# A change to a kernel

A Trainium2 kernel in raw Bass for eight cores. Each change is traced through the code before it is run; then its result is given, and at the end why.

## The inputs

From the reference program:

~~~python
kernel_name = 'mk_seq_postln_d1_jaxref_2048_fbcebd'
def setup_inputs(seed: int = 0):
    np.random.seed(seed)
    _w = jnp.asarray
    def _L0_attn_setup():
        import jax, jax.numpy as jnp
        import numpy as np
        D_MODEL = 2048
        N_HEADS = 16
        HEAD_DIM = D_MODEL // N_HEADS
        NEG_BIG = -1e+30
        key = jax.random.key(seed)
        ks = jax.random.split(key, 9)
        B, T = (2, 2048)
        s_in = 1.0 / np.sqrt(D_MODEL)
        s_hd = 1.0 / np.sqrt(D_MODEL)
        return {'q_input': jax.random.normal(ks[0], (B, T, D_MODEL), dtype=jnp.float32), 'Wq': jax.random.normal(ks[1], (D_MODEL, D_MODEL), dtype=jnp.float32) * s_in, 'bq': jnp.zeros((D_MODEL,), dtype=jnp.float32), 'Wk': jax.random.normal(ks[2], (HEAD_DIM, D_MODEL), dtype=jnp.float32) * s_in, 'bk': jnp.zeros((HEAD_DIM,), dtype=jnp.float32), 'Wv': jax.random.normal(ks[3], (HEAD_DIM, D_MODEL), dtype=jnp.float32) * s_in, 'bv': jnp.zeros((HEAD_DIM,), dtype=jnp.float32), 'Wo': jax.random.normal(ks[4], (D_MODEL, D_MODEL), dtype=jnp.float32) * s_hd, 'bo': jnp.zeros((D_MODEL,), dtype=jnp.float32)}
    _L0_attn_in = _L0_attn_setup()
    def _L0_ffn_setup():
        import jax, jax.numpy as jnp
        import numpy as np
        B, S, D, H = (4, 2048, 2048, 8192)
        def fwht(x):
            orig_shape = x.shape
            n = orig_shape[-1]
            x = x.reshape(-1, n)
            h = 1
            while h < n:
                xb = x.reshape(-1, n // (2 * h), 2, h)
                a = xb[:, :, 0, :]
                b = xb[:, :, 1, :]
                x = jnp.stack([a + b, a - b], axis=2).reshape(-1, n)
                h *= 2
            scale = jnp.asarray(1.0 / np.sqrt(n), dtype=x.dtype)
            return (x * scale).reshape(orig_shape)
        key = jax.random.key(seed)
        kx, k1, k2, k3 = jax.random.split(key, 4)
        x = jax.random.normal(kx, (B, S, D), dtype=jnp.float32)
        W1 = jax.random.normal(k1, (H, D), dtype=jnp.float32) * (1.0 / np.sqrt(D))
        W2 = jax.random.normal(k2, (D, H), dtype=jnp.float32) * (1.0 / np.sqrt(H))
        W3 = jax.random.normal(k3, (H, D), dtype=jnp.float32) * (1.0 / np.sqrt(D))
        return {'x': x, 'W1': W1, 'W2': W2, 'W3': W3}
    _L0_ffn_in = _L0_ffn_setup()
    _d = {
        "L0_attn_q_input": _L0_attn_in["q_input"],
        "L0_attn_Wq": _L0_attn_in["Wq"],
        "L0_attn_bq": _L0_attn_in["bq"],
        "L0_attn_Wk": _L0_attn_in["Wk"],
        "L0_attn_bk": _L0_attn_in["bk"],
        "L0_attn_Wv": _L0_attn_in["Wv"],
        "L0_attn_bv": _L0_attn_in["bv"],
        "L0_attn_Wo": _L0_attn_in["Wo"],
        "L0_attn_bo": _L0_attn_in["bo"],
        "L0_ffn_W1": _L0_ffn_in["W1"],
        "L0_ffn_W2": _L0_ffn_in["W2"],
        "L0_ffn_W3": _L0_ffn_in["W3"],
    }
    _x0 = _d["L0_attn_q_input"]
    _d["L0_attn_q_input"] = jax.random.normal(jax.random.fold_in(jax.random.key(seed), 1), (2, 4096, 2048), dtype=_x0.dtype)
    del _x0
    return _d
~~~

## The kernel

This version passes the check below. Parts that the changes do not touch are left out, as marked.

~~~python
import contextlib
import numpy as np
import ml_dtypes
import concourse.bass as bass
import concourse.mybir as mybir
from concourse.alu_op_type import AluOpType as ALU
from concourse.bass_utils import run_bass_kernel_spmd
F32 = mybir.dt.float32
BF16 = mybir.dt.bfloat16
U8 = mybir.dt.uint8
AF = mybir.ActivationFunctionType
AX = mybir.AxisListType
B, T, D, HN, HD, HF = 2, 4096, 2048, 16, 128, 8192
DC = D // 128
J = 8
NG = 4
SC = float(1.0 / np.sqrt(128.0))
FW = float(1.0 / np.sqrt(8192.0))
NEG = -1.0e30
EPS_LN = 1.0e-5
def build_program():
    nc = bass.Bass("TRN2", target_bir_lowering=False)
    XBT = nc.dram_tensor("XBT", [D, T], BF16, kind="ExternalInput")
    XW = nc.dram_tensor("XW", [128, DC * 1536], BF16, kind="ExternalInput")
    XOWN = nc.dram_tensor("XOWN", [1024, D], F32, kind="ExternalInput")
    WQH = nc.dram_tensor("WQH", [12, 128, DC * 128], BF16, kind="ExternalInput")
    WKS = nc.dram_tensor("WKS", [128, DC * 128], BF16, kind="ExternalInput")
    WVS = nc.dram_tensor("WVS", [128, DC * 128], BF16, kind="ExternalInput")
    WOS = nc.dram_tensor("WOS", [4, 128, 16 * 512], BF16, kind="ExternalInput")
    W1S = nc.dram_tensor("W1S", [64, 128, DC * 128], BF16, kind="ExternalInput")
    W3S = nc.dram_tensor("W3S", [64, 128, DC * 128], BF16, kind="ExternalInput")
    W2S = nc.dram_tensor("W2S", [4, 32, 128, 1024], BF16, kind="ExternalInput")
    BQC = nc.dram_tensor("BQC", [128, 16], F32, kind="ExternalInput")
    BKC = nc.dram_tensor("BKC", [128, 1], F32, kind="ExternalInput")
    BVR = nc.dram_tensor("BVR", [128, 128], F32, kind="ExternalInput")
    BOR = nc.dram_tensor("BOR", [128, D], F32, kind="ExternalInput")
    CONSTI = nc.dram_tensor("CONSTI", [128, 384], BF16, kind="ExternalInput")
    MASKI = nc.dram_tensor("MASKI", [128, 128], F32, kind="ExternalInput")
    EPSI = nc.dram_tensor("EPSI", [128, 2], F32, kind="ExternalInput")
    OUT = nc.dram_tensor("OUT", [J, 128, D], F32, kind="ExternalOutput")
    HIDD = nc.dram_tensor("HIDD", [2, 128, 64, 512], BF16)
    stack = contextlib.ExitStack()
    with stack:
        ent = stack.enter_context
        def sem(name):
            return ent(nc.semaphore(name))
        GA = ent(nc.sbuf_tensor("GA", [128, 209920], U8))
        CB = ent(nc.sbuf_tensor("CB", [128, 384], BF16))
        BQ = ent(nc.sbuf_tensor("BQ", [128, 16], F32))
        BK = ent(nc.sbuf_tensor("BK", [128, 1], F32))
        BVB = ent(nc.sbuf_tensor("BVB", [128, 128], F32))
        RS = ent(nc.sbuf_tensor("RS", [128, 16], F32))
        LNS = ent(nc.sbuf_tensor("LNS", [128, 256], F32))
        EPSB = ent(nc.sbuf_tensor("EPSB", [128, 2], F32))
        PS = ent(nc.psum_tensor("PS", [128, 4096], F32))
        pb = [PS[:, i * 512:i * 512 + 512] for i in range(8)]
        dCB = sem("dCB")
        dMask = sem("dMask")
# ... lines 59 to 68 left out
        dR = [sem("dR%d" % i) for i in range(8)]
# ... lines 70 to 80 left out
        tQK = sem("tQK")
        tAV = sem("tAV")
# ... lines 83 to 87 left out
        tH = sem("tH")
        tS2 = sem("tS2")
        tW2 = sem("tW2")
        tDend = sem("tDend")
        vQ = sem("vQ")
        vV = sem("vV")
        vMask = sem("vMask")
        vInit = sem("vInit")
        vSum = sem("vSum")
        vRec = sem("vRec")
        vAN = sem("vAN")
        vAT = sem("vAT")
        vO = sem("vO")
        vBN = sem("vBN")
# ... lines 102 to 112 left out
        sQ = sem("sQ")
        sE = sem("sE")
        sLn = sem("sLn")
        sRs = sem("sRs")
        sXT = sem("sXT")
        sSil = sem("sSil")
        sHid = sem("sHid")
        sH2 = sem("sH2")
        sLn2 = sem("sLn2")
        sRs2 = sem("sRs2")
        sNM2 = sem("sNM2")
        pBO = sem("pBO")
        pNM = sem("pNM")
        block = ent(nc.Block())
        GB = GA.bitcast(BF16)
        GF = GA.bitcast(F32)
        def vb(off, n):
            return GB[:, off // 2: off // 2 + n]
        def vf(off, n):
            return GF[:, off // 4: off // 4 + n]
        O_R = 0
        O_WO = 65536
        O_B = 131072
        O_C = 163840
        O_KT = 163840
        O_VP = 172032
        O_MASK = 180736
        O_PB = 181248
        O_PD = 187392
        O_AN = 191488
        O_BO = 197632
        O_XTM = 205824
        O_E = 196608
        O_XTB = 0
        O_WK = 49152
        O_WQ = 57344
        O_XW = 81920
        R = vf(O_R, J * D)
        kT = vb(O_KT, 4096)
        VW = 136
        vP = vb(O_VP, 32 * VW)
        vP3 = vP.rearrange("p (s x) -> p s x", x=VW)
        maskP = vf(O_MASK, 128)
        pbuf = [vb(O_PB + i * 1024, 512) for i in range(6)]
        pdiag = [vb(O_PD + i * 1024, 512) for i in range(4)]
        attn = [vb(O_AN + i * 1024, 512) for i in range(2)]
        bo = vf(O_BO, 2048)
        x1tm = vb(O_XTM, 2048)
        qT4 = vb(O_B, DC * 1024).rearrange("p (k h x) -> p k h x", k=J, h=HN)
        attnT4 = qT4
        x1T4 = qT4
        woB = [vb(O_WO + i * 16384, 8192) for i in range(4)]
        hid = vb(O_WO, 64 * 512)
        wkB = vb(O_WK, 2048)
        wvB = vb(O_WK + 4096, 2048)
        xtb = [vb(O_XTB + i * 16384, 8192) for i in (1, 2, 0)]
        wqh = [vb(O_WQ + i * 4096, 2048) for i in range(6)]
        xw3 = vb(O_XW, DC * 1536).rearrange("p (c x) -> p c x", c=DC)
        w1b = [vb(O_C + i * 4096, 2048) for i in range(2)]
        w3b = [vb(O_C + 8192 + i * 4096, 2048) for i in range(2)]
        silu = [vf(O_C + 16384 + i * 2048, 512) for i in range(2)]
        hbuf = [vb(O_C + 20480 + i * 1024, 512) for i in range(2)]
# ... lines 175 to 179 left out
        NHIN = 20
        hin = [vb(o, 1024) for o in
               [O_E + i * 2048 for i in range(4)] + [O_B + 16384 + i * 2048 for i in range(8)]
               + [O_C + i * 2048 for i in range(8)]]
        IDN = CB[:, 0:128]
        H128 = CB[:, 128:256]
        H64x2 = CB[:, 256:384]
        NU = J * NG
        def n_exp(k, g):
            return NG * 4 * (k * (k + 1) // 2) + g * 4 * (k + 1)
        def n_full(k, g):
            return n_exp(k, g) - 4 * (k * NG + g)
        tiles = [(k, g, it) for k in range(J) for g in range(NG) for it in range(4 * (k + 1))]
        NT = len(tiles)
        def score_bank(n):
            return (0, 1, 7)[n % 3]
        def p_tile(k, g, it):
            if it < 4 * k:
                return pbuf[(n_full(k, g) + it) % 6]
            return pdiag[it - 4 * k]
        def cols(k, it):
            return slice(max(0, it - 4 * k) * 32, 128)
        def av_bank(u):
            return 2 + 2 * (u % 2)
        units = ([(0, 0), (1, 0), (0, 1), (1, 1)] + [(t, th) for t in range(2, 62) for th in range(2)]
                 + [(62, 0), (63, 0), (62, 1), (63, 1)])
        def g_bank(n):
            return (2, 4, 0, 6)[n % 4]
        def kv_at(blk, v, i):
            t = 1 + 7 * (blk - 6) + 3 * v
            return t + (3 * i // 64 if v else 3 * i // 16)
        def o_from(k):
            return 23 + 79 * k
        def o_at(k, i):
            if k == J - 2 and i >= 48:
                return NT
            return o_from(k) + (72 if k == J - 2 else 54) * i // 64 + i // 16
        def rstd_at(k):
            return o_from(k) + 61
        def norm_at(k):
            return o_from(k) + 64
        def xt_at(k, c4):
            return o_from(k) + 67 + 2 * c4
        def turn_at(u):
            return 3 if u < 2 * NG else 5
        def q_bank(h):
            return 2 * h if h < 4 else 2 * (h % 2)
        def k_bank(blk):
            return 6 if blk >= 6 else 4 + 2 * (blk % 2)
        def v_bank(blk):
            return 6 if blk >= 6 else 5 + 2 * (blk % 2)
        def row_stats(k):
            return LNS[:, k * 32:k * 32 + 32]
        def s2_bank(i):
            return (1, 0, 7, 6)[i % 4]
        def heads(t):
            return t.rearrange("p (h x) -> p h x", h=4)
        def tensor(e):
            def mm(out, lhsT, rhs, start, stop, tp=None):
                if tp is None:
                    return e.matmul(out, lhsT, rhs, start=start, stop=stop,
                                    skip_group_check=True)
                return e.matmul(out, lhsT, rhs, start=start, stop=stop,
                                skip_group_check=True, tile_position=tp)
            def q_mm(h, c, w):
                for th in range(2):
                    m = mm(pb[q_bank(h) + th][:], w, xw3[:, c, th * 512:th * 512 + 512],
                           c == 0, c == DC - 1)
                if c == DC - 1:
                    m.then_inc(tQ, 1)
            def q_head(h):
                e.wait_ge(dWQH[(h - 4) % 6], 16 * ((h - 4) // 6 + 1))
                e.wait_ge(sQ, h - 3 if h < 6 else h - 1)
                e.wait_ge(vQ, h - 3 if h < 6 else h - 1)
                for c in range(DC):
                    q_mm(h, c, wqh[(h - 4) % 6][:, c * 128:c * 128 + 128])
            def k_mm(blk, c):
                m = mm(pb[k_bank(blk)][:], wkB[:, c * 128:c * 128 + 128],
                       xtb[blk % 3][:, c * 512:c * 512 + 512], c == 0, c == DC - 1)
                if c == DC - 1:
                    m.then_inc(tK, 1)
            def v_mm(blk, i):
                kt, c = i // 16, i % 16
                m = mm(pb[v_bank(blk)][:, kt * 128:kt * 128 + 128],
                       xtb[blk % 3][:, c * 512 + kt * 128:c * 512 + kt * 128 + 128],
                       wvB[:, c * 128:c * 128 + 128], c == 0, c == DC - 1)
                if i == 63:
                    m.then_inc(tV, 1)
# ... lines 268 to 295 left out
            def turn(u):
                e.wait_ge(vAN, u + 1)
                for j in range(4):
                    m = mm(pb[av_bank(u)][:, j * 128:j * 128 + 128],
                           attn[u % 2][:, j * 128:j * 128 + 128], IDN, True, True)
                m.then_inc(tAT, 1)
            def av(k, g, it):
                u = k * NG + g
                nn = n_exp(k, g) + it
                if it == 0 and u >= 2:
                    e.wait_ge(vAT, u - 1)
                if it == 0 and g == 0:
                    e.wait_ge(vV, k + 1)
                e.wait_ge(sE, nn + 1)
                for j in range(4):
                    o = av_bank(u) * 512 + j * 256
                    m = mm(PS[:, o:o + 129], p_tile(k, g, it)[:, j * 128:j * 128 + 128],
                           vP3[:, it, 0:129], it == 0 and j % 2 == 0, it == 4 * k + 3)
                m.then_inc(tAV, 1)
            def o_mm(k, i, bank):
                oc, h = i // 16, i % 16
                if i == 0:
                    e.wait_ge(vAT, NG * (k + 1))
                if h == 0 and k == 0:
                    e.wait_ge(dWO[oc], 16)
                m = mm(pb[bank][:], attnT4[:, k, h, :],
                       woB[oc][:, h * 512:h * 512 + 512], h == 0, h == HN - 1)
                if h == HN - 1:
                    m.then_inc(tO, 1)
            def x1_turn(k, c4, bank):
                if c4 == 0:
                    e.wait_ge(vNM, k + 1)
                for ci in range(4):
                    c = c4 * 4 + ci
                    m = mm(pb[bank][:, ci * 128:ci * 128 + 128], x1tm[:, c * 128:c * 128 + 128], IDN,
                           True, True)
                m.then_inc(tXT, 1)
            def beside(nn):
                for blk in (6, 7):
                    for c in range(16):
# ... lines 336 to 348 left out
                for k in range(J - 1):
# ... lines 350 to 358 left out
                    for c4 in range(4):
                        if k < J - 2 and xt_at(k, c4) == nn:
                            if c4 == 0:
                                e.wait_ge(vO, 4 * k + 4)
                            else:
                                e.wait_ge(vXT, 4 * k + c4)
                            x1_turn(k, c4, 6)
            e.wait_ge(dCB, 16)
            e.wait_ge(vInit, 2)
            e.wait_ge(sQ, 16)
            e.wait_ge(vQ, 16)
            for k in range(J):
                for g in range(NG):
                    u = k * NG + g
                    for it in range(4 * (k + 1)):
                        nn = n_exp(k, g) + it
                        if g == 0 and it == 0:
                            e.wait_ge(sK, k + 1)
                        if nn == 2:
                            e.wait_ge(vV, 6)
                        if nn >= 3:
                            e.wait_ge(sE, nn - 2)
                        cs = cols(k, it)
                        mm(heads(pb[score_bank(nn)])[:, :, cs], kT[:, it * 128:it * 128 + 128],
                           qT4[:, k, 4 * g:4 * g + 4, cs], True, True).then_inc(tQK, 1)
                        if nn >= 2:
                            av(*tiles[nn - 2])
                        if it == turn_at(u) and u > 0:
                            turn(u - 1)
                        beside(nn)
            av(*tiles[NT - 2])
            av(*tiles[NT - 1])
            beside(NT)
            turn(NU - 1)
            for i in range(64):
# ... lines 394 to 399 left out
                o_mm(7, i, bank)
            def chain(n, w, bank):
                th = units[n][1]
                for c in range(DC):
                    m = mm(pb[bank][:], w[:, c * 128:c * 128 + 128],
                           x1T4[:, 4 * th:4 * th + 4, c, :], c == 0, c == DC - 1)
                return m
            def h128(n):
                e.wait_ge(vHM, n + 1)
                mm(pb[g_bank(n)][:], H128, hbuf[n % 2], True, True).then_inc(tH, 1)
            for n in range(128):
                tau, th = units[n]
# ... lines 412 to 417 left out
                else:
                    e.wait_ge(sHid, n - 3)
                e.wait_ge(dW1[tau % 2], 16 * (tau // 2 + 1))
                chain(n, w1b[tau % 2], g_bank(n)).then_inc(tG, 1)
                if n == 1:
                    e.wait_ge(vO, 32)
# ... lines 424 to 429 left out
                if n >= 4:
                    e.wait_ge(vHM, n - 3)
                e.wait_ge(dW3[tau % 2], 16 * (tau // 2 + 1))
                chain(n, w3b[tau % 2], g_bank(n) + 1).then_inc(tL, 1)
            def stage2(tg, m):
                i = 64 * tg + m
# ... lines 436 to 448 left out
                mm(pb[s2_bank(i)][:], H64x2, hin[i // 2 % NHIN][:, i % 2 * 512:i % 2 * 512 + 512],
                   True, True).then_inc(tS2, 1)
            def down(ps_, m, tt):
                tg, pair = ps_ // 4, 32 * ps_ + m // 2
                if ps_ % 4 == 0 and tt == 0:
                    i = 64 * tg + m
                    if i % 2 == 0:
                        e.wait_ge(sH2, i // 2 + 1)
                    else:
                        e.wait_ge(vH2, i // 2 + 1)
                e.wait_ge(dW2[pair % NW2], 16 * (pair // NW2 + 1))
                if m == 0 and ps_ > 0:
                    e.wait_ge(vD, 4 * (ps_ - 1) + tt + 1)
                o = (m % 2) * 512
                d = mm(pb[2 + tt][:], hid[:, m * 512 + tt * 128:m * 512 + tt * 128 + 128],
                       w2b[pair % NW2][:, o:o + 512], m == 0, m == 63)
                if tt == 3 and m % 2 == 1:
                    d.then_inc(tW2, 1)
                elif m == 63:
                    d.then_inc(tDend, 1)
# ... lines 469 to 498 left out
                    stage2(ps_ // 4, 63)
                for tt in range(4):
                    for m in range(64 - last, 64):
                        down(ps_, m, tt)
        def vector(e):
            e.memset(vP3[:, :, 128:129], 1.0).then_inc(vInit, 1)
            e.memset(vb(O_PD, 4 * 512), 0.0).then_inc(vInit, 1)
            def q_out(h):
                e.wait_ge(tQ, h + 1)
                e.tensor_scalar_add(qT4[:, 4:8, h, :], heads(pb[q_bank(h) + 1]),
                                    BQ[:, h:h + 1]).then_inc(vQ, 1)
            def v_out(blk):
                e.wait_ge(tV, blk + 1)
                e.tensor_add(vP3[:, 4 * blk:4 * blk + 4, 0:128], heads(pb[v_bank(blk)]),
                             BVB[:].unsqueeze(1).to_broadcast([128, 4, 128])).then_inc(vV, 1)
            e.wait_ge(dBQ, 16)
# ... lines 515 to 525 left out
            def divide(u):
                ps = PS[:, av_bank(u) * 512:av_bank(u) * 512 + 1024].rearrange("p (h x) -> p h x", h=4)
                rs = RS[:, (u % 2) * 8:(u % 2) * 8 + 4]
                rec = RS[:, (u % 2) * 8 + 4:(u % 2) * 8 + 8]
                e.wait_ge(tAV, n_exp(*divmod(u + 1, NG)))
                e.tensor_scalar_add(rs, ps[:, :, 128], 1e-30).then_inc(vSum, 1)
                e.wait_ge(vSum, u + 1)
                e.reciprocal(rec, rs).then_inc(vRec, 1)
                e.wait_ge(vRec, u + 1)
                if u >= 2:
                    e.wait_ge(tAT, u - 1)
                e.tensor_mul(heads(attn[u % 2]), ps[:, :, 0:128],
                             rec.unsqueeze(2).to_broadcast([128, 4, 128])).then_inc(vAN, 1)
            def turned(u):
                k, g = u // NG, u % NG
                e.wait_ge(tAT, u + 1)
                e.tensor_copy(attnT4[:, k, 4 * g:4 * g + 4, :],
                              heads(pb[av_bank(u)])).then_inc(vAT, 1)
            def o_out(k, oc, bank):
                r = R[:, k * 2048 + oc * 512:k * 2048 + oc * 512 + 512]
                st = row_stats(k)
                if oc == 0:
                    e.wait_ge(pBO, k + 1)
                e.wait_ge(tO, 4 * k + oc + 1)
                e.tensor_add(r, pb[bank][:], r).then_inc(vO, 1)
                e.wait_ge(vO, 4 * k + oc + 1)
                e.bn_stats(st[:, oc * 6:oc * 6 + 6], r).then_inc(vBN, 1)
                if oc == 3:
                    e.wait_ge(vBN, 4 * k + 4)
                    e.bn_aggr(st[:, 24:26], st[:, 0:24]).then_inc(vAggr, 1)
            def norm(k):
                st = row_stats(k)
                e.wait_ge(sRs, k + 1)
                e.wait_ge(tXT, 4 * k)
                e.tensor_scalar(x1tm, R[:, k * 2048:k * 2048 + 2048], st[:, 24:25], st[:, 27:28],
                                op0=ALU.subtract, op1=ALU.mult).then_inc(vNM, 1)
            def x1_turned(k, c4, bank):
                e.wait_ge(tXT, 4 * k + c4 + 1)
                e.tensor_copy(x1T4[:, k, c4 * 4:c4 * 4 + 4, :], heads(pb[bank])).then_inc(vXT, 1)
            def beside(nn):
                for blk in (6, 7):
                    if kv_at(blk, 1, 63) == nn:
                        v_out(blk)
                for k in range(J - 1):
                    for oc in range(4):
                        if o_at(k, 16 * oc + 15) == nn:
                            o_out(k, oc, 6)
                    if k < J - 2 and norm_at(k) == nn:
                        norm(k)
                    for c4 in range(4):
                        if k < J - 2 and xt_at(k, c4) == nn:
                            x1_turned(k, c4, 6)
            e.wait_ge(dMask, 16)
            mask3 = maskP.rearrange("p (h x) -> p h x", h=4)
            for k in range(J):
                for g in range(NG):
                    u = k * NG + g
                    for it in range(4 * (k + 1)):
                        nn = n_exp(k, g) + it
                        if it >= 4 * k:
                            q4 = it - 4 * k
                            e.wait_ge(tQK, nn + 1)
                            b = heads(pb[score_bank(nn)])[:, :, q4 * 32:q4 * 32 + 32]
                            e.tensor_add(b, b, mask3).then_inc(vMask, 1)
                        if it == 1 and u > 0:
                            divide(u - 1)
                        if it == turn_at(u) and u > 0:
                            turned(u - 1)
                        beside(nn)
            divide(NU - 1)
            turned(NU - 1)
            o_out(6, 3, 6)
            norm(6)
            for oc in range(3):
                o_out(7, oc, (0, 1, 7, 6)[oc])
# ... lines 601 to 604 left out
            for n in range(128):
# ... lines 606 to 611 left out
                e.wait_ge(tL, n + 1)
                e.tensor_mul(hbuf[n % 2], silu[n % 2], pb[g_bank(n) + 1][:]).then_inc(vHM, 1)
            def s2_out(i):
                m = i % 64
                e.wait_ge(tS2, i + 1)
                e.tensor_copy(hid[:, m * 512:m * 512 + 512], pb[s2_bank(i)][:]).then_inc(vH2, 1)
            def quarter(ps_, tt):
                k, dq = 4 * (ps_ // 4) + tt, ps_ % 4
                if tt < 3:
                    e.wait_ge(tDend, 3 * ps_ + tt + 1)
                else:
                    e.wait_ge(tW2, 32 * (ps_ + 1))
                r = R[:, k * 2048 + dq * 512:k * 2048 + dq * 512 + 512]
                e.wait_ge(pNM, k + 1)
                e.tensor_add(r, pb[2 + tt][:], r).then_inc(vD, 1)
                e.wait_ge(vD, 4 * ps_ + tt + 1)
                e.bn_stats(row_stats(k)[:, dq * 6:dq * 6 + 6], r).then_inc(vBN2, 1)
            def normalise(k):
                st = row_stats(k)
                x = R[:, k * 2048 + 1024:k * 2048 + 2048]
                e.wait_ge(vBN2, 16 * (k // 4) + 12 + k % 4 + 1)
                e.bn_aggr(st[:, 24:26], st[:, 0:24]).then_inc(vAggr2, 1)
                e.wait_ge(sRs2, k + 1)
                e.wait_ge(vAggr2, k + 1)
                e.tensor_scalar(st[:, 28:29], st[:, 24:25], st[:, 27:28], -1.0,
                                op0=ALU.mult, op1=ALU.mult).then_inc(vNB2, 1)
                e.tensor_scalar(x, x, st[:, 24:25], st[:, 27:28],
                                op0=ALU.subtract, op1=ALU.mult).then_inc(vNM2, 1)
            for i in range(1, 64, 2):
                s2_out(i)
# ... lines 642 to 654 left out
                    quarter(ps_, tt)
                    if ps_ == 7:
                        normalise(4 + tt)
        def scalar(e):
            def q_out(h):
                e.wait_ge(tQ, h + 1)
                e.activation(qT4[:, 0:4, h, :], heads(pb[q_bank(h)]), AF.Identity,
                             bias=BQ[:, h:h + 1]).then_inc(sQ, 1)
            def k_out(blk):
                e.wait_ge(tK, blk + 1)
                e.activation(kT[:, blk * 512:blk * 512 + 512], pb[k_bank(blk)][:], AF.Identity,
                             bias=BK[:]).then_inc(sK, 1)
            e.wait_ge(dBQ, 16)
# ... lines 668 to 672 left out
                q_out(7 + blk)
            q_out(11)
            k_out(4)
            for h in (12, 13, 14, 15):
                q_out(h)
            k_out(5)
            full = [n_exp(k, g) + it for k in range(J) for g in range(NG) for it in range(4 * k)]
            def full_at(f):
                return full[f]
            def rstd(k):
                st = row_stats(k)
                e.wait_ge(vAggr, k + 1)
                e.activation(st[:, 26:27], st[:, 25:26], AF.Ln, bias=EPSB[:, 1:2]).then_inc(sLn, 1)
                e.wait_ge(sLn, k + 1)
                e.activation(st[:, 27:28], st[:, 26:27], AF.Exp, scale=-0.5).then_inc(sRs, 1)
            def x1_turned(k, c4, bank):
                e.wait_ge(tXT, 4 * k + c4 + 1)
                e.copy(x1T4[:, k, c4 * 4:c4 * 4 + 4, :], heads(pb[bank])).then_inc(sXT, 1)
            nmask = 0
            e.wait_ge(vInit, 2)
            e.wait_ge(dEPS, 16)
            for k in range(J):
                for g in range(NG):
                    u = k * NG + g
                    for it in range(4 * (k + 1)):
                        nn = n_exp(k, g) + it
                        if it >= 4 * k:
                            nmask += 1
                            e.wait_ge(vMask, nmask)
                            if u >= 1:
                                e.wait_ge(tAV, n_exp(k, g) - 4 + it - 4 * k + 1)
                        else:
                            e.wait_ge(tQK, nn + 1)
                            f = n_full(k, g) + it
                            if f >= 6:
                                e.wait_ge(tAV, full_at(f - 6) + 1)
                        cs = cols(k, it)
                        e.activation(heads(p_tile(k, g, it))[:, :, cs],
                                     heads(pb[score_bank(nn)])[:, :, cs], AF.Exp,
                                     scale=SC).then_inc(sE, 1)
                        for blk in (6, 7):
                            if kv_at(blk, 0, 15) == nn:
                                k_out(blk)
                        for kn in range(J - 2):
                            if rstd_at(kn) == nn:
                                rstd(kn)
            rstd(6)
# ... lines 720 to 722 left out
            def hid_out(n):
                e.wait_ge(tH, n + 1)
                if n >= 4:
                    e.wait_ge(dHst[n % 4], 16 * (n // 4))
                e.activation(hst[n % 4], pb[g_bank(n)][:], AF.Identity, scale=FW).then_inc(sHid, 1)
            for n in range(128):
                e.wait_ge(tG, n + 1)
                if n >= 2:
                    e.wait_ge(vHM, n - 1)
                e.activation(silu[n % 2], pb[g_bank(n)][:], AF.Silu).then_inc(sSil, 1)
                if n == 1:
                    for c4 in (0, 2):
# ... lines 735 to 737 left out
            def s2_out(i):
                m = i % 64
                e.wait_ge(tS2, i + 1)
                e.copy(hid[:, m * 512:m * 512 + 512], pb[s2_bank(i)][:]).then_inc(sH2, 1)
            def normalise(k):
                st = row_stats(k)
                x = R[:, k * 2048:k * 2048 + 1024]
                e.wait_ge(vAggr2, k + 1)
                e.activation(st[:, 26:27], st[:, 25:26], AF.Ln, bias=EPSB[:, 1:2]).then_inc(sLn2, 1)
                e.wait_ge(sLn2, k + 1)
                e.activation(st[:, 27:28], st[:, 26:27], AF.Exp, scale=-0.5).then_inc(sRs2, 1)
                e.wait_ge(sRs2, k + 1)
                e.wait_ge(vNB2, k + 1)
                e.activation(x, x, AF.Identity, bias=st[:, 28:29],
                             scale=st[:, 27:28]).then_inc(sNM2, 1)
# ... lines 753 to 760 left out
        def gpsimd(e):
            e.dma_start(BQ[:], BQC[:]).then_inc(dBQ, 16)
            e.dma_start(BK[:], BKC[:]).then_inc(dBK, 16)
            e.dma_start(BVB[:], BVR[:]).then_inc(dBV, 16)
            e.dma_start(maskP, MASKI[:]).then_inc(dMask, 16)
            e.dma_start(EPSB[:], EPSI[:]).then_inc(dEPS, 16)
            e.dma_start(CB[:], CONSTI[:]).then_inc(dCB, 16)
            e.wait_ge(dXW[12], 16)
            for h in range(4, 16):
                if h >= 7:
                    e.wait_ge(tQ, h - 3)
                e.dma_start(wqh[(h - 4) % 6], WQH[h - 4]).then_inc(dWQH[(h - 4) % 6], 16)
            e.dma_start(bo, BOR[:]).then_inc(dBO, 16)
            e.wait_ge(dBO, 16)
            for k in range(J):
                r = R[:, k * 2048:k * 2048 + 2048]
                e.wait_ge(dR[k], 16)
                e.tensor_add(r, r, bo).then_inc(pBO, 1)
            def norm(k):
                st = row_stats(k)
                r = R[:, k * 2048:k * 2048 + 2048]
                e.wait_ge(vNM, k + 1)
                e.tensor_scalar(r, r, st[:, 24:25], st[:, 27:28],
                                op0=ALU.subtract, op1=ALU.mult).then_inc(pNM, 1)
            for k in range(6):
                norm(k)
            e.wait_ge(tAV, NT)
            for tau in range(2):
                e.dma_start(w1b[tau], W1S[tau]).then_inc(dW1[tau], 16)
                e.dma_start(w3b[tau], W3S[tau]).then_inc(dW3[tau], 16)
            norm(6)
            norm(7)
            for tau in range(2, 64):
                n = units.index((tau - 2, 1))
                e.wait_ge(tG, n + 1)
                e.dma_start(w1b[tau % 2], W1S[tau]).then_inc(dW1[tau % 2], 16)
                e.wait_ge(tL, n + 1)
                e.dma_start(w3b[tau % 2], W3S[tau]).then_inc(dW3[tau % 2], 16)
            e.wait_ge(pBO, 8)
            for i in range(64):
                tg, mp = i // 32, i % 32
                if i == 0:
                    for sl in range(4):
                        e.wait_ge(dHst[sl], 16 * (32 if sl < 2 else 31))
                if i == 4:
                    e.wait_ge(tL, 128)
# ... lines 807 to 823 left out
        def sync(e):
# ... lines 825 to 834 left out
            def r_load(k):
                e.dma_start(R[:, k * 2048:k * 2048 + 2048],
                            XOWN[k * 128:k * 128 + 128, :]).then_inc(dR[k], 16)
            e.wait_ge(tQ, 16)
            e.dma_start(woB[0], WOS[0]).then_inc(dWO[0], 16)
# ... lines 840 to 848 left out
            def w2_load(pair):
                dq, mp = (pair // 32) % 4, pair % 32
                e.dma_start(w2b[pair % NW2], W2S[dq, mp]).then_inc(dW2[pair % NW2], 16)
            for n in range(128):
                tau, th = units[n]
                e.wait_ge(sHid, n + 1)
                e.dma_start(HIDD[th, :, tau], hst[n % 4]).then_inc(dHst[n % 4], 16)
                if n == 96:
                    for pair in range(5):
# ... lines 858 to 877 left out
def _host_inputs(inputs):
# ... lines 879 to 887 left out
    bo = np.asarray(inputs["L0_attn_bo"], f32)
# ... lines 889 to 891 left out
    C = np.ascontiguousarray
    bfc = ml_dtypes.bfloat16
    WQS = C(Wq[:512].reshape(512, 16, 128).transpose(2, 1, 0)).astype(bfc)
    WQH = C(Wq[512:].reshape(12, 128, 16, 128).transpose(0, 3, 2, 1)).reshape(12, 128, 2048).astype(bfc)
    WOS = C(Wo.reshape(4, 512, 16, 128).transpose(0, 3, 2, 1)).reshape(4, 128, 16 * 512).astype(bfc)
    WKS = C(Wk.reshape(128, 16, 128).transpose(2, 1, 0)).reshape(128, 16 * 128).astype(bfc)
    WVS = C(Wv.reshape(128, 16, 128).transpose(2, 1, 0)).reshape(128, 16 * 128).astype(bfc)
# ... lines 899 to 906 left out
    CONST = np.zeros((128, 384), dtype=bf)
    CONST[:, 0:128] = np.eye(128, dtype=bf)
    def hadamard(n):
        M = np.array([[1.0]], dtype=np.float32)
        while M.shape[0] < n:
            M = np.block([[M, M], [M, -M]])
        return M
# ... lines 914 to 920 left out
    for core in range(8):
        b, r = core // 4, core % 4
        xb = x[b]
        xbT = C(xb.T).astype(bfc)
        xown = C(xb.reshape(8, 4, 4, 32, D)[:, :, r].reshape(1024, D))
        xTown = C(xown.reshape(1024, 16, 128).transpose(2, 1, 0)).astype(bfc)
        XWa = C(np.concatenate([xTown, WQS], axis=2)).reshape(128, 16 * 1536)
        sp = np.arange(128)[:, None]
        tp = np.arange(32)[None, :]
        maskP = np.tile(np.where(sp >= r * 32 + tp, NEG, 0.0).astype(f32), (1, 4))
        in_maps.append({
            "XBT": xbT, "XW": XWa, "XOWN": xown,
            "WQH": WQH, "WKS": WKS, "WVS": WVS, "WOS": WOS,
            "W1S": W1S, "W3S": W3S, "W2S": W2S,
            "BQC": BQCa, "BKC": BKCa, "BVR": BVRa, "BOR": BORa,
            "CONSTI": CONST, "MASKI": maskP,
            "EPSI": EPSIv,
        })
    return in_maps
def kernel(**inputs):
    in_maps = _host_inputs(inputs)
    nc = build_program()
    res = run_bass_kernel_spmd(nc, in_maps, core_ids=list(range(8)))
    out = np.empty((B, T, D), dtype=np.float32)
    for core in range(8):
        b, r = core // 4, core % 4
        o = np.asarray(res.results[core]["OUT"])
        out[b].reshape(8, 4, 4, 32, D)[:, :, r] = o.reshape(8, 4, 32, D)
    return out
~~~

## The check

Each version is built for the chip and then run in the instruction-level simulator with its race detector on. The run must end, and the outputs must be finite and agree with the reference within bounds. A version can fail by a data race, a semaphore race, a deadlock, NaN or inf, wrong values, a read of memory that it has not written, or a refusal by the build. The simulator fills memory that was never written with NaN and refuses most reads of bytes that still belong to an earlier tile. The race detector takes semaphore waits and drains, with what follows from them, as order. Queue order serves between TensorE's matmuls and transposes, except in the row-tile case below; on another engine it does not order a compute instruction's write after an earlier compute instruction's read, whatever the distance. It also counts as data races, when nothing orders them, two engines on one PSUM bank and 32-partition quadrant, reads included; two matmuls from different row tiles of one tiling mode into one bank and quadrant; and two Pool instructions in which different Q7 cores both read or both write the same 16 partitions, the cores being counted from each operand's start partition. A wait on an engine's compute instruction covers its earlier compute instructions. Most reads of SBUF or PSUM bytes last written under another tensor's name are refused, padding included.

## Change 1, to the kernel above

~~~diff
--- before.py
+++ after.py
@@ -16,7 +16,7 @@
 NG = 4
 SC = float(1.0 / np.sqrt(128.0))
 FW = float(1.0 / np.sqrt(8192.0))
-NEG = -1.0e30
+BIG = 3.3895314e38
 EPS_LN = 1.0e-5
 def build_program():
     nc = bass.Bass("TRN2", target_bir_lowering=False)
@@ -35,7 +35,7 @@
     BVR = nc.dram_tensor("BVR", [128, 128], F32, kind="ExternalInput")
     BOR = nc.dram_tensor("BOR", [128, D], F32, kind="ExternalInput")
     CONSTI = nc.dram_tensor("CONSTI", [128, 384], BF16, kind="ExternalInput")
-    MASKI = nc.dram_tensor("MASKI", [128, 128], F32, kind="ExternalInput")
+    MASKI = nc.dram_tensor("MASKI", [128, 128], BF16, kind="ExternalInput")
     EPSI = nc.dram_tensor("EPSI", [128, 2], F32, kind="ExternalInput")
     OUT = nc.dram_tensor("OUT", [J, 128, D], F32, kind="ExternalOutput")
     HIDD = nc.dram_tensor("HIDD", [2, 128, 64, 512], BF16)
@@ -91,7 +91,6 @@
         tDend = sem("tDend")
         vQ = sem("vQ")
         vV = sem("vV")
-        vMask = sem("vMask")
         vInit = sem("vInit")
         vSum = sem("vSum")
         vRec = sem("vRec")
@@ -121,6 +120,7 @@
         sLn2 = sem("sLn2")
         sRs2 = sem("sRs2")
         sNM2 = sem("sNM2")
+        pMask = sem("pMask")
         pBO = sem("pBO")
         pNM = sem("pNM")
         block = ent(nc.Block())
@@ -138,7 +138,6 @@
         O_VP = 172032
         O_MASK = 180736
         O_PB = 181248
-        O_PD = 187392
         O_AN = 191488
         O_BO = 197632
         O_XTM = 205824
@@ -152,15 +151,15 @@
         VW = 136
         vP = vb(O_VP, 32 * VW)
         vP3 = vP.rearrange("p (s x) -> p s x", x=VW)
-        maskP = vf(O_MASK, 128)
-        pbuf = [vb(O_PB + i * 1024, 512) for i in range(6)]
-        pdiag = [vb(O_PD + i * 1024, 512) for i in range(4)]
+        maskP = vb(O_MASK, 128)
+        NP = 10
+        pbuf = [vb(O_PB + i * 1024, 512) for i in range(NP)]
         attn = [vb(O_AN + i * 1024, 512) for i in range(2)]
         bo = vf(O_BO, 2048)
         x1tm = vb(O_XTM, 2048)
-        qT4 = vb(O_B, DC * 1024).rearrange("p (k h x) -> p k h x", k=J, h=HN)
-        attnT4 = qT4
-        x1T4 = qT4
+        q5 = vb(O_B, DC * 1024).rearrange("p (k g x h) -> p k g x h", k=J, g=NG, h=4)
+        q4r = vb(O_B, DC * 1024).rearrange("p (k g x) -> p k g x", k=J, g=NG)
+        x1T4 = vb(O_B, DC * 1024).rearrange("p (k c x) -> p k c x", k=J, c=DC)
         woB = [vb(O_WO + i * 16384, 8192) for i in range(4)]
         hid = vb(O_WO, 64 * 512)
         wkB = vb(O_WK, 2048)
@@ -187,18 +186,16 @@
         NU = J * NG
         def n_exp(k, g):
             return NG * 4 * (k * (k + 1) // 2) + g * 4 * (k + 1)
-        def n_full(k, g):
-            return n_exp(k, g) - 4 * (k * NG + g)
         tiles = [(k, g, it) for k in range(J) for g in range(NG) for it in range(4 * (k + 1))]
         NT = len(tiles)
         def score_bank(n):
             return (0, 1, 7)[n % 3]
-        def p_tile(k, g, it):
-            if it < 4 * k:
-                return pbuf[(n_full(k, g) + it) % 6]
-            return pdiag[it - 4 * k]
-        def cols(k, it):
-            return slice(max(0, it - 4 * k) * 32, 128)
+        def p_tile(n):
+            return pbuf[n % NP]
+        def quarter_of(k, it):
+            return max(0, it - 4 * k)
+        def n_diag(k, g, it):
+            return 4 * (k * NG + g) + it - 4 * k + 1
         def av_bank(u):
             return 2 + 2 * (u % 2)
         units = ([(0, 0), (1, 0), (0, 1), (1, 1)] + [(t, th) for t in range(2, 62) for th in range(2)]
@@ -222,6 +219,13 @@
             return o_from(k) + 67 + 2 * c4
         def turn_at(u):
             return 3 if u < 2 * NG else 5
+        def bo_at(nn):
+            k, g, it = tiles[nn]
+            if k == 1 and it in (1, 2):
+                return 2 * g + it - 1
+            if k in (3, 4) and it in (1, 3, 5, 7) and 4 * (k - 3) + g < 6:
+                return 8 + 4 * (4 * (k - 3) + g) + it // 2
+            return None
         def q_bank(h):
             return 2 * h if h < 4 else 2 * (h % 2)
         def k_bank(blk):
@@ -306,11 +310,15 @@
                     e.wait_ge(vAT, u - 1)
                 if it == 0 and g == 0:
                     e.wait_ge(vV, k + 1)
-                e.wait_ge(sE, nn + 1)
-                for j in range(4):
+                q0 = quarter_of(k, it)
+                if it < 4 * k:
+                    e.wait_ge(sE, nn + 1)
+                else:
+                    e.wait_ge(pMask, n_diag(k, g, it))
+                for j in range(q0, 4):
                     o = av_bank(u) * 512 + j * 256
-                    m = mm(PS[:, o:o + 129], p_tile(k, g, it)[:, j * 128:j * 128 + 128],
-                           vP3[:, it, 0:129], it == 0 and j % 2 == 0, it == 4 * k + 3)
+                    m = mm(PS[:, o:o + 129], p_tile(nn)[:, j * 128:j * 128 + 128],
+                           vP3[:, it, 0:129], it == 0 and j % 2 == 0, it == 4 * k + j)
                 m.then_inc(tAV, 1)
             def o_mm(k, i, bank):
                 oc, h = i // 16, i % 16
@@ -318,7 +326,7 @@
                     e.wait_ge(vAT, NG * (k + 1))
                 if h == 0 and k == 0:
                     e.wait_ge(dWO[oc], 16)
-                m = mm(pb[bank][:], attnT4[:, k, h, :],
+                m = mm(pb[bank][:], q5[:, k, h // 4, :, h % 4],
                        woB[oc][:, h * 512:h * 512 + 512], h == 0, h == HN - 1)
                 if h == HN - 1:
                     m.then_inc(tO, 1)
@@ -364,7 +372,7 @@
                                 e.wait_ge(vXT, 4 * k + c4)
                             x1_turn(k, c4, 6)
             e.wait_ge(dCB, 16)
-            e.wait_ge(vInit, 2)
+            e.wait_ge(vInit, 1)
             e.wait_ge(sQ, 16)
             e.wait_ge(vQ, 16)
             for k in range(J):
@@ -378,9 +386,9 @@
                             e.wait_ge(vV, 6)
                         if nn >= 3:
                             e.wait_ge(sE, nn - 2)
-                        cs = cols(k, it)
-                        mm(heads(pb[score_bank(nn)])[:, :, cs], kT[:, it * 128:it * 128 + 128],
-                           qT4[:, k, 4 * g:4 * g + 4, cs], True, True).then_inc(tQK, 1)
+                        c0 = 128 * quarter_of(k, it)
+                        mm(pb[score_bank(nn)][:, c0:512], kT[:, it * 128:it * 128 + 128],
+                           q4r[:, k, g, c0:512], True, True).then_inc(tQK, 1)
                         if nn >= 2:
                             av(*tiles[nn - 2])
                         if it == turn_at(u) and u > 0:
@@ -502,10 +510,9 @@
                         down(ps_, m, tt)
         def vector(e):
             e.memset(vP3[:, :, 128:129], 1.0).then_inc(vInit, 1)
-            e.memset(vb(O_PD, 4 * 512), 0.0).then_inc(vInit, 1)
             def q_out(h):
                 e.wait_ge(tQ, h + 1)
-                e.tensor_scalar_add(qT4[:, 4:8, h, :], heads(pb[q_bank(h) + 1]),
+                e.tensor_scalar_add(q5[:, 4:8, h // 4, :, h % 4], heads(pb[q_bank(h) + 1]),
                                     BQ[:, h:h + 1]).then_inc(vQ, 1)
             def v_out(blk):
                 e.wait_ge(tV, blk + 1)
@@ -539,13 +546,11 @@
             def turned(u):
                 k, g = u // NG, u % NG
                 e.wait_ge(tAT, u + 1)
-                e.tensor_copy(attnT4[:, k, 4 * g:4 * g + 4, :],
-                              heads(pb[av_bank(u)])).then_inc(vAT, 1)
+                e.tensor_copy(q4r[:, k, g, :], pb[av_bank(u)][:]).then_inc(vAT, 1)
             def o_out(k, oc, bank):
                 r = R[:, k * 2048 + oc * 512:k * 2048 + oc * 512 + 512]
                 st = row_stats(k)
-                if oc == 0:
-                    e.wait_ge(pBO, k + 1)
+                e.wait_ge(pBO, 4 * k + oc + 1)
                 e.wait_ge(tO, 4 * k + oc + 1)
                 e.tensor_add(r, pb[bank][:], r).then_inc(vO, 1)
                 e.wait_ge(vO, 4 * k + oc + 1)
@@ -575,18 +580,11 @@
                     for c4 in range(4):
                         if k < J - 2 and xt_at(k, c4) == nn:
                             x1_turned(k, c4, 6)
-            e.wait_ge(dMask, 16)
-            mask3 = maskP.rearrange("p (h x) -> p h x", h=4)
             for k in range(J):
                 for g in range(NG):
                     u = k * NG + g
                     for it in range(4 * (k + 1)):
                         nn = n_exp(k, g) + it
-                        if it >= 4 * k:
-                            q4 = it - 4 * k
-                            e.wait_ge(tQK, nn + 1)
-                            b = heads(pb[score_bank(nn)])[:, :, q4 * 32:q4 * 32 + 32]
-                            e.tensor_add(b, b, mask3).then_inc(vMask, 1)
                         if it == 1 and u > 0:
                             divide(u - 1)
                         if it == turn_at(u) and u > 0:
@@ -658,7 +656,7 @@
         def scalar(e):
             def q_out(h):
                 e.wait_ge(tQ, h + 1)
-                e.activation(qT4[:, 0:4, h, :], heads(pb[q_bank(h)]), AF.Identity,
+                e.activation(q5[:, 0:4, h // 4, :, h % 4], heads(pb[q_bank(h)]), AF.Identity,
                              bias=BQ[:, h:h + 1]).then_inc(sQ, 1)
             def k_out(blk):
                 e.wait_ge(tK, blk + 1)
@@ -676,9 +674,6 @@
             for h in (12, 13, 14, 15):
                 q_out(h)
             k_out(5)
-            full = [n_exp(k, g) + it for k in range(J) for g in range(NG) for it in range(4 * k)]
-            def full_at(f):
-                return full[f]
             def rstd(k):
                 st = row_stats(k)
                 e.wait_ge(vAggr, k + 1)
@@ -688,27 +683,17 @@
             def x1_turned(k, c4, bank):
                 e.wait_ge(tXT, 4 * k + c4 + 1)
                 e.copy(x1T4[:, k, c4 * 4:c4 * 4 + 4, :], heads(pb[bank])).then_inc(sXT, 1)
-            nmask = 0
-            e.wait_ge(vInit, 2)
             e.wait_ge(dEPS, 16)
             for k in range(J):
                 for g in range(NG):
                     u = k * NG + g
                     for it in range(4 * (k + 1)):
                         nn = n_exp(k, g) + it
-                        if it >= 4 * k:
-                            nmask += 1
-                            e.wait_ge(vMask, nmask)
-                            if u >= 1:
-                                e.wait_ge(tAV, n_exp(k, g) - 4 + it - 4 * k + 1)
-                        else:
-                            e.wait_ge(tQK, nn + 1)
-                            f = n_full(k, g) + it
-                            if f >= 6:
-                                e.wait_ge(tAV, full_at(f - 6) + 1)
-                        cs = cols(k, it)
-                        e.activation(heads(p_tile(k, g, it))[:, :, cs],
-                                     heads(pb[score_bank(nn)])[:, :, cs], AF.Exp,
+                        c0 = 128 * quarter_of(k, it)
+                        e.wait_ge(tQK, nn + 1)
+                        if nn >= NP:
+                            e.wait_ge(tAV, nn - NP + 1)
+                        e.activation(p_tile(nn)[:, c0:512], pb[score_bank(nn)][:, c0:512], AF.Exp,
                                      scale=SC).then_inc(sE, 1)
                         for blk in (6, 7):
                             if kv_at(blk, 0, 15) == nn:
@@ -772,31 +757,39 @@
                 e.dma_start(wqh[(h - 4) % 6], WQH[h - 4]).then_inc(dWQH[(h - 4) % 6], 16)
             e.dma_start(bo, BOR[:]).then_inc(dBO, 16)
             e.wait_ge(dBO, 16)
-            for k in range(J):
-                r = R[:, k * 2048:k * 2048 + 2048]
-                e.wait_ge(dR[k], 16)
-                e.tensor_add(r, r, bo).then_inc(pBO, 1)
+            e.wait_ge(dMask, 16)
+            for nn in range(NT):
+                k, g, it = tiles[nn]
+                if it >= 4 * k:
+                    q0 = 128 * quarter_of(k, it)
+                    p = p_tile(nn)[:, q0:q0 + 128]
+                    e.wait_ge(sE, nn + 1)
+                    e.tensor_tensor(p, p, maskP, op=ALU.min).then_inc(pMask, 1)
+                if bo_at(nn) is not None:
+                    kr, oc = bo_at(nn) // 4, bo_at(nn) % 4
+                    r = R[:, kr * 2048 + oc * 512:kr * 2048 + oc * 512 + 512]
+                    if oc == 0:
+                        e.wait_ge(dR[kr], 16)
+                    e.tensor_add(r, r, bo[:, oc * 512:oc * 512 + 512]).then_inc(pBO, 1)
             def norm(k):
                 st = row_stats(k)
                 r = R[:, k * 2048:k * 2048 + 2048]
                 e.wait_ge(vNM, k + 1)
                 e.tensor_scalar(r, r, st[:, 24:25], st[:, 27:28],
                                 op0=ALU.subtract, op1=ALU.mult).then_inc(pNM, 1)
-            for k in range(6):
-                norm(k)
             e.wait_ge(tAV, NT)
             for tau in range(2):
                 e.dma_start(w1b[tau], W1S[tau]).then_inc(dW1[tau], 16)
                 e.dma_start(w3b[tau], W3S[tau]).then_inc(dW3[tau], 16)
-            norm(6)
-            norm(7)
             for tau in range(2, 64):
                 n = units.index((tau - 2, 1))
                 e.wait_ge(tG, n + 1)
                 e.dma_start(w1b[tau % 2], W1S[tau]).then_inc(dW1[tau % 2], 16)
                 e.wait_ge(tL, n + 1)
                 e.dma_start(w3b[tau % 2], W3S[tau]).then_inc(dW3[tau % 2], 16)
-            e.wait_ge(pBO, 8)
+                if tau < 10:
+                    norm(tau - 2)
+            e.wait_ge(pBO, 32)
             for i in range(64):
                 tg, mp = i // 32, i % 32
                 if i == 0:
@@ -927,7 +920,7 @@
         XWa = C(np.concatenate([xTown, WQS], axis=2)).reshape(128, 16 * 1536)
         sp = np.arange(128)[:, None]
         tp = np.arange(32)[None, :]
-        maskP = np.tile(np.where(sp >= r * 32 + tp, NEG, 0.0).astype(f32), (1, 4))
+        maskP = np.repeat(np.where(sp >= r * 32 + tp, 0.0, BIG).astype(bfc), 4, axis=1)
         in_maps.append({
             "XBT": xbT, "XW": XWa, "XOWN": xown,
             "WQH": WQH, "WKS": WKS, "WVS": WVS, "WOS": WOS,
~~~

### Trace

1. Hunks in order.
- `NEG` goes and `BIG` comes. `MASKI` becomes bf16.
- Semaphore `vMask` goes and `pMask` comes.
- `pdiag` goes; `pbuf` has NP=10 slots and `maskP` is a bf16 view.
- `qT4` is split into `q5` (k g x h), `q4r` (k g x) and `x1T4` (k c x).
- Helpers: `p_tile(n)`, `quarter_of`, `n_diag`, `bo_at`.
- TensorE: `av` skips quarters below q0 and waits pMask on diagonal tiles. `o_mm` reads `q5`. Scores cover c0:512. vInit wait becomes 1.
- VectorE: the pdiag memset and mask add go. `q_out` and `turned` use the new layout. `o_out` waits pBO 4k+oc+1.
- ScalarE: `q_out` layout; exp waits tQK and tAV nn-9.
- Pool: masks by min, adds bo in 32 pieces, and runs `norm(0..7)` at tau 2..9.
- Host: mask is 0 or BIG, each column repeated 4 times.

2. Space. `pbuf` ends at 181248+10*1024 = 191488 = O_AN. vP ends at 172032+8704 = 180736 = O_MASK; the mask takes 256 of its 512 bytes. Nothing overlaps.

3. Layout. Per (k,g), `q5` puts token x and head h at column 4x+h, in 512 columns. `q_out` writes `[:, 0:4, h // 4, :, h % 4]`, shape [128,4,128], matching `heads(pb)`; VectorE takes k 4..7, disjoint. A score bank then has columns 4x+h, so tokens 32q..32q+31 fill 128q..128q+127. The host's `np.repeat(...,4,axis=1)` gives column 4*tp+h, the same order. AV j yields partitions (x%32,h) and 128 values of d. The turn puts d on partitions and column 128j+4(x%32)+h, which is 4x+h. `turned` copies that straight into `q4r`, and `o_mm` takes `q5[:, k, h // 4, :, h % 4]`: 128 tokens of head h at step 4. The heads are not mixed.

4. Are the skipped quarters right? The tokens of core r in quarter j of block k are at 512k+128j+32r+tp. Key tile 4k+q lies wholly after quarters j<q, wholly before j>q, and cuts j=q. `range(q0, 4)` drops j<q, and the mask works on q0:q0+128. For k=0, it=0, q0=0, so every j is written at the first tile.

5. PSUM flags. Start is set at it=0 for j=0 and j=2, one per bank (offsets 0,256 and 512,768). The Trainium skill's PSUM page says such a start clears the whole bank's bits in the written quadrants, so j=1 and j=3 overwrite on clear bits. Later tiles have start False and accumulate. At it=4k+3 only j=3 runs, `m` is defined, and tAV still rises once per tile. `divide` reads column 128 of all four, each written.

6. Values. A masked p is min(exp,0)=0; an unmasked one is min(exp,BIG)=exp. BIG rounds to the largest finite bf16, so no inf. Unmasked future scores are of ordinary size and their keys are loaded, since `wait_ge(sK, k + 1)` covers tiles up to 4k+3. A row with no key has sum 1e-30 and numerator 0, giving 0 as before.

7. Does AV read a tile before it is masked? n_diag = 4u+(it-4k)+1. Tile 0 gives 1, tile 3 gives 4, tile 20 (k=1,g=0,it=4) gives 4*4+1 = 17, tile 575 gives 128. Pool increments in exactly that order. Columns above the masked quarter come from ScalarE; Pool waited `sE, nn + 1`, so the pMask wait carries that too.

8. Slot reuse: exp 10 waits tAV 1, exp 575 waits tAV 566. AV nn-10 itself followed its mask, so the chain mask → pMask → AV → tAV → exp → sE → next mask also orders Pool's later write after its earlier read. Pool reads only bytes that exp wrote in c0:512.

9. Score banks 0,1,7: score nn waits sE nn-2, the exp of nn-3. VectorE used to touch these banks between; its access is gone. Exp now waits tQK directly. Bank 7 at nn=2 still has the vV 6 wait. Unit 1 writes bank 4, read earlier by `k_out(4)`: its AV waits pMask 5, Pool waited sE 5, and k_out precedes that on ScalarE.

10. Removed waits. ScalarE no longer waits vInit or vMask: the memset of those slots is gone too, and `rstd` keeps vAggr. VectorE loses its tQK waits: `divide` keeps tAV, `turned` keeps tAT, whose turn follows the unit's scores on TensorE. The ones column is the first vInit, still awaited by TensorE. dMask is awaited by Pool before the loop.

11. bo pieces. k=1: tiles 17,18 give 0,1; 25,26 give 2,3; 33,34 give 4,5; 41,42 give 6,7. k=3: from tile 97, values 8..23. k=4, g=0,1: 24..31. Total 32, ascending, as the pBO counts assume. `o_out(0,0)` falls at 35 and needs 1; `o_out(1,0)` falls after 102 and needs 5; `o_out(2,0)` falls after 181 and needs 9. Pool has passed each piece with only earlier exps needed.

12. Could Pool stall on dR[0] at tile 17 and starve AV? The waits before `r_load` are partly left out. R0 aliases xtb[2] (byte 0), used by block 5 last. Blocks 6 and 7 alias R2..R5, and kv_at ends at 13, well before dR[2] at tile 97. Printed lines show no cycle; the unseen waits remain a small doubt.

13. Cycle through masking: AV nn-2 needs mask nn-2, which needs exp nn-2, which needs score nn-2 and AV nn-12. All are issued earlier on TensorE.

14. Moved `norm`. Norm(0) comes at tau=2 after tG 3 and norm(7) at tau=9. VectorE's norm(7) feeds x1 block 7, needed by unit n=2, and neither of the two needs a Pool load past tau 1, so no loop. `quarter` keeps `wait_ge(pNM, k + 1)` before writing R or the statistics. R written by VectorE is covered by vNM.

15. Reuse after attention. `silu` covers the mask and pbuf[0..2], and its ScalarE write waits tG; that chain follows AV 575, which waited pMask 128, so Pool's mask reads are over. `hbuf` waits tL likewise. `hin` covers most of bo, and Pool waits pBO 32 first. TensorE's vO 32 at n=1 carries the last bo add for other engines.

16. Legality. Pool's min has SBUF operands only, bf16, all starting at partition 0, so cores keep their own partitions. Strided bf16 weights at step 4 are within the TensorE page's range for column steps. Sizes agree: 16384/(8*4*4)=128.

17. Nothing found breaks order or values. The riskiest new access is AV's read of a tile written by ScalarE and partly rewritten by Pool; `e.wait_ge(pMask, n_diag(k, g, it))` closes it. The forecast is a pass, with the hidden Sync waits before `r_load` as the main remaining doubt.

Verdict before the run: it passes the check (chance of passing: 87 in 100).

### Result

The version was refused by the build.

~~~text
AssertionError: tensor_tensor on nc.gpsimd: min with in0 dt.bfloat16, in1 dt.bfloat16 and out dt.bfloat16 has no Pool-engine datapath: with a floating-point out the Pool engine runs only pow, or add, subtract and mult on floating-point inputs (neuron-cc: NCC_IBIR766 "the Pool engine only supports pow/add/subtract/mult for float TensorTensor", or NCC_IXCG966 / NCC_IXCG083 when in0 is a 32- or 64-bit integer); use nc.vector.tensor_tensor
  line 935, in kernel: nc = build_program()
  line 868, in build_program: block.gpsimd(gpsimd)
  line 767, in gpsimd: e.tensor_tensor(p, p, maskP, op=ALU.min).then_inc(pMask, 1)
~~~

## Trying a fix

The message refuses Pool's `e.tensor_tensor(p, p, maskP, op=ALU.min)`: both inputs and the output are bf16, and for a floating-point output Pool runs only pow, or add, subtract and mult on floating-point inputs. Change 1 brought the line in. Step 16 checked the operands' memory, dtype and partitions but never whether Pool has `min`. The repair needs a Pool operation on that list which leaves a visible p as it is and makes a hidden one 0. `ALU.mult` does so once the host's mask holds 1.0 in place of `BIG`. Moving `min` to VectorE, as the message suggests, would give up masking on Pool and its `pMask` order. Pool's other printed arithmetic, `tensor_add` and the subtract and mult of `norm`, stays within the list.

~~~diff
--- before.py
+++ after.py
@@ -17,5 +17,4 @@
 SC = float(1.0 / np.sqrt(128.0))
 FW = float(1.0 / np.sqrt(8192.0))
-BIG = 3.3895314e38
 EPS_LN = 1.0e-5
 def build_program():
@@ -765,5 +764,5 @@
                     p = p_tile(nn)[:, q0:q0 + 128]
                     e.wait_ge(sE, nn + 1)
-                    e.tensor_tensor(p, p, maskP, op=ALU.min).then_inc(pMask, 1)
+                    e.tensor_tensor(p, p, maskP, op=ALU.mult).then_inc(pMask, 1)
                 if bo_at(nn) is not None:
                     kr, oc = bo_at(nn) // 4, bo_at(nn) % 4
@@ -921,5 +920,5 @@
         sp = np.arange(128)[:, None]
         tp = np.arange(32)[None, :]
-        maskP = np.repeat(np.where(sp >= r * 32 + tp, 0.0, BIG).astype(bfc), 4, axis=1)
+        maskP = np.repeat(np.where(sp >= r * 32 + tp, 0.0, 1.0).astype(bfc), 4, axis=1)
         in_maps.append({
             "XBT": xbT, "XW": XWa, "XOWN": xown,
~~~

Multiplying by 1.0 leaves a bf16 value exact, and a finite hidden value times 0.0 is 0. Only an exp that overflowed to infinity would give NaN, and the inputs make scores of ordinary size. Both factors are exact in bf16. Addresses, counts and waits stay as they were, so no new ordering risk comes in. The build stopped before any race was looked for, so a wait among the left-out lines that leaned on `vMask` remains the main doubt. Chance of passing: 84 in 100.

The patched version passed the check.

The run confirms that Pool accepts `ALU.mult` on these bf16 operands and that outputs and waits hold with a mask of 0.0 and 1.0; the patched version was not run on a chip. The patch cures the fault, with no wait added and the masking still on Pool. It gives up one property of `min`: an infinite hidden exponential would have become 0, where the product gives NaN. The forecast's doubt about left-out lines did not come true: a wait there that named `vMask` would have stopped the build, since the semaphore is no longer defined.

## Why change 1 failed

The deciding rule comes from the build's message: it concerns the arithmetic operation on an engine together with the dtypes, and the address, size and order of the operands do not enter into it. Before the change the mask was VectorE's `e.tensor_add(b, b, mask3)` on scores in PSUM, so masking asked no arithmetic of Pool, which only issued the load of `maskP`. The first diagonal tile, `nn` = 0, already issues the new operation, so `build_program` ends there.

On a chip. The build refuses this version, so no program exists and nothing reaches a chip.

The trace in hindsight. Step 16 went wrong by what it left out: "Pool's min has SBUF operands only, bf16, all starting at partition 0" is true of the operands, but it does not make the operation legal. Step 17's forecast of a pass rests on that gap. The kernel before the change gave a warning: Pool's printed compute lines there use `e.tensor_add(r, r, bo)` and a `tensor_scalar` with `ALU.subtract` and `ALU.mult`. No Pool `min` stood in the printed passing code, so the operation was new on that engine and needed its own check. Step 6 proved the arithmetic of `min` right, which says nothing of its legality.

Steps 7 and 8, on the `pMask` counts and the reuse of the slots, hold and carry over to the patched version.

To carry over. When elementwise work moves from VectorE to Pool, check the ALU operation together with the dtypes, beyond memory space and partitions: per the message, a Pool `tensor_tensor` with a floating-point output takes only pow, or add, subtract and mult on floating-point inputs, so `min` is refused.
